# A change to a kernel

A Trainium2 kernel in raw Bass. Each change is traced through the code before it is run; then its result is given, and at the end why.

## The inputs

From the reference program:

~~~python
kernel_name = 'mk_hybrid_d1_jaxref_r8_817ec0'
~~~

The reference program's inputs, by name, type and shape:

~~~text
L0_attn_a_data: float32 [2, 512, 512]
L0_attn_a_mask: int32 [512, 512]
L0_attn_a_weight: float32 [512, 512]
L0_attn_a_bias: float32 [512]
L0_attn_b_in_proj_w: float32 [18560, 512]
L0_attn_b_conv_w: float32 [10240, 1, 4]
L0_attn_b_conv_b: float32 [10240]
L0_attn_b_dt_bias: float32 [128]
L0_attn_b_A_log: float32 [128]
L0_attn_b_D: float32 [128]
L0_attn_b_norm_w: float32 [8192]
L0_attn_b_out_proj_w: float32 [512, 8192]
L0_ffn_gate_w: int32 [512, 1792]
L0_ffn_gate_z: int32 [4, 1792]
L0_ffn_gate_s: float32 [4, 1792]
L0_ffn_up_w: int32 [512, 1792]
L0_ffn_up_z: int32 [4, 1792]
L0_ffn_up_s: float32 [4, 1792]
L0_ffn_down_w: int32 [1792, 512]
L0_ffn_down_z: int32 [14, 512]
L0_ffn_down_s: float32 [14, 512]
~~~

## The kernel

This version passes the check below. Parts that the changes do not touch are left out, as marked.

~~~python
from contextlib import ExitStack
import concourse.bass as bass
from concourse import mybir
P = 128
F32 = mybir.dt.float32
F32R = mybir.dt.float32r
BF16 = mybir.dt.bfloat16
I32 = mybir.dt.int32
ALU = mybir.AluOpType
ACT = mybir.ActivationFunctionType
AX_X = mybir.AxisListType.X
B, S, D = 2, 512, 512
T = B * S // P
KT = D // P
LN_EPS = 1e-5
BLK = 32
I = 1792
# ... lines 18 to 20 left out
H, HD, NS, CS = 128, 64, 128, 128
G = 8
INNER = H * HD
CONV = INNER + 2 * G * NS
GATE_T, X_T, B_T, C_T, DT_T = 0, INNER // P, 2 * INNER // P, 2 * INNER // P + G, 2 * INNER // P + 2 * G
TAPS = 4
CPB = S // CS
# ... lines 28 to 30 left out
PAIR = 2 * HD
JP = INNER // PAIR
K = B * JP
OFFC = CPB - 1
HALF = 4
TPS = CPB // HALF
PASSES = ((0, 0), (0, 1), (1, 0))
def build(nc, x_in, mask_t, wa_t, bias_a, w_in, conv_w, conv_b, dt_bias, a_log, d_res, norm_w, w_out,
          gu_w, gu_z, gu_s, dn_w, dn_z, dn_s, x_mid, e_t, a_parts, out):
    with ExitStack() as ctx:
        def sem(name):
            return ctx.enter_context(nc.semaphore(name))
        def scope():
            inner = ExitStack()
            def sb(name, shape, dt=F32):
                return inner.enter_context(nc.sbuf_tensor(name, shape, dt))
            return inner, sb
        def banks(name):
            inner = ExitStack()
            return inner, [inner.enter_context(nc.psum_tensor(f"{name}{i}", [P, 512], F32)) for i in range(8)]
        banks_ctx, bank = banks("bank")
        ident = ctx.enter_context(nc.sbuf_tensor("ident", [P, P], F32))
        tri = ctx.enter_context(nc.sbuf_tensor("tri", [P, P], F32))
        ones = ctx.enter_context(nc.sbuf_tensor("ones", [P, P], F32))
        consts_zero = sem("consts_zero")
        consts_ready = sem("consts_ready")
        class Norm:
            def __init__(self, name, sb, x, lnt):
                self.x, self.lnt = x, lnt
                self.stats = sb(name + "_stats", [P, T, 6])
                self.mv = sb(name + "_mv", [P, T, 2])
                self.rstd = sb(name + "_rstd", [P, T])
                self.xn = sb(name + "_xn", [P, 2, D])
                self.stats_done = sem(name + "_stats_done")
                self.std_done = sem(name + "_std_done")
                self.xn_done = sem(name + "_xn_done")
                self.turned = sem(name + "_turned")
                self.hi_done = sem(name + "_hi_done")
                self.lo_done = sem(name + "_lo_done")
        def norm_vector(dve, n, meanwhile=None):
# ... lines 71 to 96 left out
        def norm_tensor(pe, n):
            for t in range(T):
                pe.wait_ge(n.xn_done, t + 1)
                if t >= 2:
                    pe.wait_ge(n.lo_done, t - 1)
                for k in range(KT):
                    last = nc.tensor.transpose(bank[4 + t % 2][:, k * P:(k + 1) * P],
                                               n.xn[:, t % 2, k * P:(k + 1) * P], ident[:])
                last.then_inc(n.turned, 1)
        def norm_scalar(act, n, meanwhile=None):
            act.wait_ge(n.stats_done, 2 * T + 1)
            nc.scalar.activation(n.rstd[:], n.rstd[:], ACT.Sqrt).then_inc(n.std_done, 1)
            if meanwhile:
                meanwhile()
            for t in range(T):
                act.wait_ge(n.turned, t + 1)
                nc.scalar.activation(n.lnt[:, 0, :, t * P:(t + 1) * P],
                                     bank[4 + t % 2][:].rearrange("p (k c) -> p k c", k=KT),
                                     ACT.Copy).then_inc(n.hi_done, 1)
        x_sb_ctx = ExitStack()
        xr = x_sb_ctx.enter_context(nc.sbuf_tensor("xr", [P, T, D], F32))
        scope_a, sb = scope()
        lnt = sb("a_lnt", [P, 2, KT, T * P], F32R)
# ... lines 120 to 132 left out
        with nc.Block() as block:
            @block.sync
            def _(sp):
                sp.dma_start(xr[:], x_in.rearrange("(t p) d -> p t d", p=P)).then_inc(a_x, 16)
                sp.dma_start(mask_sb[:], mask_t).then_inc(a_w, 16)
                sp.dma_start(wa_raw[:], wa_t).then_inc(a_w, 16)
                sp.dma_start(bias_sb[:], bias_a.to_broadcast([P, D])).then_inc(a_w, 16)
# ... lines 140 to 182 left out
            def _(act):
                norm_scalar(act, na)
                act.wait_ge(wa_masked, 1)
                nc.scalar.activation(wa[:, 0], wa_raw[:], ACT.Copy).then_inc(wa_hi, 1)
            @block.tensor
            def _(pe):
# ... lines 189 to 194 left out
                pe.wait_ge(na.lo_done, T)
                for t in range(T):
                    if t >= 2:
                        pe.wait_ge(a_bias, t - 1)
                    for i, (k, (a, b)) in enumerate((k, ab) for k in range(KT) for ab in PASSES):
                        last = nc.tensor.matmul(bank[3 + t % 2][:], lnt[:, a, k, t * P:(t + 1) * P], wa[:, b, k],
# ... lines 201 to 207 stand in the diff
            gu_q = sb(name + "_gu_q", [P, 2, GU], I32)
            gu_zr = sb(name + "_gu_zr", [P, 2, GU], I32)
# ... lines 210 to 235 left out
            def load(sp, p, j):
# ... lines 237 to 242 left out
                sp.dma_start(dn_zr[:, j], row(dn_z).to_broadcast([P, D])).then_inc(dn_loaded[j], 16)
                sp.dma_start(dn_sr[:, j], row(dn_s).to_broadcast([P, D])).then_inc(dn_loaded[j], 16)
            with nc.Block() as block:
                @block.sync
                def _(sp):
                    for j in range(2):
                        load(sp, 0, j)
                    with sp.Fori(1, PAIRS) as p:
                        for j in range(2):
# ... lines 252 to 257 stand in the diff
                    sp.wait_ge(stored, 16 * T)
                @block.vector
                def _(dve):
# ... lines 261 to 288 left out
                    def body(p, last, first=False):
# ... lines 290 to 297 left out
                        if not last:
                            deq_gu(p + 1, 1)
                        for t in range(T):
# ... lines 301 to 306 stand in the diff
                    with dve.Fori(1, PAIRS - 1) as p:
                        body(p, False)
                    body(PAIRS - 1, True)
                @block.gpsimd
                def _(pool):
# ... lines 312 to 367 left out
                def _(pe):
                    def body(p, last, first=False):
# ... lines 370 to 386 left out
                        for t in range(T):
                            if t % 4 == 0:
                                pe.wait_ge(h_lo, 4 * p + (3 + t // 4))
                            if not (first and t < 4):
                                pe.wait_ge(res_done, T * p + (t - 3))
                            for i, (j, (a, b)) in enumerate((j, ab) for j in range(2) for ab in PASSES):
                                mm = nc.tensor.matmul(dn_bank[t % 4][:], h[:, j, a, t * P:(t + 1) * P], dn[:, j, b],
                                                      start=(i == 0), stop=(i == 5))
                            mm.then_inc(dn_mm, 1)
                    norm_tensor(pe, n)
                    body(0, False, True)
                    with pe.Fori(1, PAIRS - 1) as p:
# ... lines 399 to 573 stand in the diff
        gt = sb("gt", [P, 2, S])
        b_tok = sb("b_tok", [P, 2, OFFC * NS])
        a_left = sb("a_left", [P, 2, 2, S], BF16)
        a_right = sb("a_right", [P, 2, 2, S], BF16)
        ce = sb("ce", [P, 2, 2, OFFC * CS])
        em = sb("em", [P, 2, S])
        x_dt = sb("x_dt", [P, S])
# ... lines 581 to 589 stand in the diff
        a_zero, a_ones = sem("a_zero"), sem("a_ones")
        w_hi, w_lo, wo_hi, wo_lo = sem("w_hi"), sem("w_lo"), sem("wo_hi"), sem("wo_lo")
# ... lines 592 to 601 left out
        def need(eng, s, n):
            if n > 0:
                eng.wait_ge(s, n)
# ... lines 605 to 613 left out
        def units_of(k):
            if k < 0:
                return [("b", 0), ("c", 0), ("x", 0), ("z", 0)]
            return ([("x", k + 1), ("z", k + 1)] if k + 1 < K else []) + bc_units(k)
# ... lines 618 to 620 left out
        UNIT = {}
        CONVED = {}
        RINGED = {}
# ... lines 624 to 652 left out
            return [k - 2] if 2 <= k <= K + 1 else []
# ... lines 654 to 667 stand in the diff
                    sp.wait_ge(a_ones, 4)
                    need(sp, arg_mm, k - 1)
                    sp.dma_start(a_right[0:3, k % 2], a_parts[0:3, h:h + 2, b * S:(b + 1) * S])\
# ... lines 671 to 674 left out
                    sp.dma_start(ce[:, k % 2], e_t[h:h + 2, b * S + CS:(b + 1) * S]
                                 .rearrange("(o h) t -> o h t", o=1).to_broadcast([P, 2, OFFC * CS]))\
                        .then_inc(e_loaded[k % 2], 16)
# ... lines 678 to 686 stand in the diff
                        load_args(k + 1)
# ... lines 688 to 690 left out
            def _(pe):
                def ring_free(banked):
                    at = RINGED[banked] - 3
# ... lines 694 to 706 left out
                def project(unit):
                    u, b, dst = UNIT[unit], unit_batch(unit), ring_bank(unit)
                    ring_free(unit)
                    pe.wait_ge(w_lo, u + 1)
                    for i, (k, (wp, xp)) in enumerate((k, ab) for k in range(KT) for ab in PASSES):
                        mm = nc.tensor.matmul(dst[:], w_sb[:, u % WR, wp, k * P:(k + 1) * P],
                                              lnt[:, xp, k, b * S:(b + 1) * S],
                                              start=(i == 0), stop=(i == 3 * KT - 1))
                    mm.then_inc(prj_mm, 1)
                def gram(n):
# ... lines 717 to 725 left out
                    for c in range(OFFC):
                        mm = nc.tensor.transpose(dst[:, c * CS:(c + 1) * CS], bc[:, n % 2, 0, c * CS:(c + 1) * CS],
                                                 ident[:])
                    mm.then_inc(btok_mm, 1)
                def arguments(k):
                    pe.wait_ge(a_loaded[k % 2], 32 * (k // 2 + 1))
                    need(pe, em_done, k)
                    for h in range(2):
                        for c in range(CPB):
                            mm = nc.tensor.matmul(ARG[:, h, c * CS:(c + 1) * CS],
                                                  a_left[:, k % 2, h, c * CS:(c + 1) * CS],
                                                  a_right[:, k % 2, h, c * CS:(c + 1) * CS], start=True, stop=True)
# ... lines 738 to 743 stand in the diff
                        mm = nc.tensor.transpose(XT[:, c * CS:(c + 1) * CS], xc[:, k % 3, c * CS:(c + 1) * CS],
                                                 ident[:])
                    mm.then_inc(xt_mm, 1)
# ... lines 747 to 752 stand in the diff
                                              b_tok[:, k // QG % 2, c * NS:(c + 1) * NS],
                                              x_dec[:, c * PAIR:(c + 1) * PAIR], start=True, stop=True)
                    mm.then_inc(st_mm, 1)
                def outputs(k):
# ... lines 757 to 761 left out
                    for c in range(CPB):
                        for h in range(2):
                            at = (2 * c + h) * HD
# ... lines 765 to 774 left out
                    mm.then_inc(yt_mm, 1)
                def project_out(i, t):
                    dst = ring_bank(("out", (i, t)))
                    ring_free(("out", (i, t)))
                    pe.wait_ge(yg_lo, HALF * (i + 1))
                    pe.wait_ge(wo_lo, HALF * (i + 1))
                    for m, (j, (yp, wp)) in enumerate((j, ab) for j in range(HALF * i, HALF * (i + 1))
                                                      for ab in PASSES):
# ... lines 783 to 791 stand in the diff
                    if 1 <= k <= K:
# ... lines 793 to 807 left out
            def _(act):
                def w_high(unit):
                    u = UNIT[unit]
                    act.wait_ge(w_loaded[u % NR], 16 * (u // NR + 1))
                    need(act, prj_mm, u - WR + 1)
                    nc.scalar.activation(w_sb[:, u % WR, 0], w_raw[:, u % NR], ACT.Copy).then_inc(w_hi, 1)
# ... lines 814 to 850 left out
                def y_high(k):
                    act.wait_ge(yg_done, k + 1)
                    if k >= OR:
                        act.wait_ge(out_mm, CPB * ((k - OR) // HALF + 1))
                    nc.scalar.activation(ygs[:, k % OR, 0], sz[:, k % 3], ACT.Copy).then_inc(yg_hi, 1)
                def wo_high(j):
                    act.wait_ge(wo_loaded[j % 2], 16 * (j // 2 + 1))
# ... lines 858 to 875 stand in the diff
                        w_high(unit)
# ... lines 877 to 899 left out
            def _(dve):
# ... lines 901 to 914 left out
                def mask_gram(n):
                    dve.wait_ge(gram_mm, n + 1)
                    nc.vector.tensor_tensor(
                        gt[:, n % 2].rearrange("p (c l) -> p c l", l=CS),
                        ring_bank(("gram", n))[:].rearrange("p (c l) -> p c l", l=CS),
                        tri[:].rearrange("p (o l) -> p o l", o=1).to_broadcast([P, CPB, CS]),
                        ALU.mult).then_inc(gt_done, 1)
                def by_head(a, n):
# ... lines 923 to 928 stand in the diff
                                            by_head(dec_q[:, k, 0:OFFC], 2 * OFFC), ALU.mult)\
                        .then_inc(xdec_done, 1)
                    need(dve, yt_mm, k)
                    nc.vector.tensor_tensor(x_dt[:].rearrange("p (m q) -> p m q", q=HD),
                                            XT[:].rearrange("p (m q) -> p m q", q=HD),
# ... lines 934 to 939 stand in the diff
                        dve.wait_ge(st_part, (2 * OFFC - 2) * k + 2 * c - 1)
                        for h in range(2):
                            at = 2 * pair(k) + h
                            last = c == OFFC - 1 and h == 1
# ... lines 944 to 965 left out
                def gate(k):
# ... lines 967 to 973 left out
                    nc.vector.scalar_tensor_tensor(out=sz[:, k % 3], in0=y[:, k % 2],
                                                   scalar=nw[:, j:j + 1], in1=sz[:, k % 3],
                                                   op0=ALU.mult, op1=ALU.mult).then_inc(yg_done, 1)
                def y_low(k):
                    dve.wait_ge(yg_hi, k + 1)
                    nc.vector.tensor_tensor(ygs[:, k % OR, 1], sz[:, k % 3], ygs[:, k % OR, 0].bitcast(F32), ALU.subtract).then_inc(yg_lo, 1)
# ... lines 980 to 1000 stand in the diff
                    for i, t in out_tiles(k - 1):
# ... lines 1002 to 1018 left out
            def _(pool):
                def w_low(unit):
                    u = UNIT[unit]
                    pool.wait_ge(w_hi, u + 1)
                    nc.gpsimd.tensor_tensor(w_sb[:, u % WR, 1], w_raw[:, u % NR], w_sb[:, u % WR, 0].bitcast(F32),
                                            ALU.subtract).then_inc(w_lo, 1)
                def wo_low(j):
                    pool.wait_ge(wo_hi, j + 1)
                    nc.gpsimd.tensor_tensor(wo[:, j % WOR, 1], wo_raw[:, j % 2], wo[:, j % WOR, 0].bitcast(F32),
                                            ALU.subtract).then_inc(wo_lo, 1)
                def sum_squares(k):
                    part = ysq[:, batch(k) * S:(batch(k) + 1) * S]
# ... lines 1031 to 1038 stand in the diff
                        w_low(unit)
                    for j in wo_of(k):
# ... lines 1041 to 1049 left out
        banks_ctx, bank = banks("bank_e")
        scope_e, sb = scope()
# ... lines 1052 to 1055 left out
        with nc.Block() as block:
            @block.sync
            def _(sp):
                sp.dma_start(x_end[:], x_mid.rearrange("(t p) d -> p t d", p=P)).then_inc(e_x, 16)
            @block.tensor
            def _(pe):
                for t in range(T):
                    mm = nc.tensor.matmul(bank[0][:, t:t + 1], ysq[:, t * P:(t + 1) * P], ones[:, 0:1],
                                          start=True, stop=True)
                mm.then_inc(ssq_mm, 1)
            @block.vector
            def _(dve):
                dve.wait_ge(ssq_mm, 1)
                nc.vector.tensor_scalar(eps_row[:], bank[0][:, 0:T], 1.0 / INNER, LN_EPS, ALU.mult, ALU.add)\
                    .then_inc(mean_done, 1)
                dve.wait_ge(root_done, 1)
                nc.vector.reciprocal(eps_row[:], eps_row[:]).then_inc(factor_done, 1)
                dve.wait_ge(factor_done, 1)
                dve.wait_ge(e_x, 16)
                for t in range(T):
                    nc.vector.scalar_tensor_tensor(out=acc[:, t], in0=acc[:, t], scalar=eps_row[:, t:t + 1],
                                                   in1=x_end[:, t], op0=ALU.mult, op1=ALU.add).then_inc(e_done, 1)
                dve.wait_ge(e_done, T)
            @block.scalar
            def _(act):
                act.wait_ge(mean_done, 1)
# ... lines 1082 to 1087 stand in the diff
def kernel(**inputs):
    import numpy as np
# ... lines 1090 to 1101 left out
    data = get("attn_a_data")
# ... lines 1103 to 1107 left out
        "w_in": tiles(get("attn_b_in_proj_w").T, P),
# ... lines 1109 to 1125 left out
    x_mid = nc.dram_tensor("x_mid", (B * S, D), F32, kind="Internal").ap()
    e_t = nc.dram_tensor("e_t", (H, B * S), F32, kind="Internal").ap()
    a_parts = nc.dram_tensor("a_parts", (6, H, B * S), BF16, kind="Internal").ap()
# ... lines 1129 to 1132 left out
~~~

## The check

Each version is built for the chip and then run in the instruction-level simulator with its race detector on. The run must end, and the outputs must be finite and agree with the reference within bounds. A version can fail by a data race, a semaphore race, a deadlock, NaN or inf, wrong values, a read of memory that it has not written, or a refusal by the build. The simulator fills memory that was never written with NaN and refuses most reads of bytes that still belong to an earlier tile.

## Change 1, to the kernel above

~~~diff
--- before.py
+++ after.py
@@ -201,7 +201,7 @@
                                                 start=(i == 0), stop=(i == 3 * KT - 1))
                     last.then_inc(a_mm, 1)
         scope_a.close()
-        def ffn(name, xr, dst):
+        def ffn(name, xr, dst, also_load=None, also_after=None):
             inner, sb = scope()
             lnt = sb(name + "_lnt", [P, 2, KT, T * P], F32R)
             n = Norm(name + "_n", sb, xr, lnt)
@@ -252,6 +252,8 @@
                             sp.wait_ge(gu_deq, 2 * p + (j - 1))
                             sp.wait_ge(dn_deq, 2 * p + (j - 1))
                             load(sp, p, j)
+                    if also_load:
+                        also_load(sp)
                     for t in range(T):
                         sp.wait_ge(res_done, (PAIRS - 1) * T + t + 1)
                         sp.dma_start(dst[t * P:(t + 1) * P, :], xr[:, t]).then_inc(stored, 16)
@@ -301,6 +303,9 @@
                             dve.wait_ge(dn_mm, T * p + (t + 1))
                             nc.vector.tensor_tensor(xr[:, t], xr[:, t], dn_bank[t % 4][:], ALU.add)\
                                 .then_inc(res_done, 1)
+                            if last and also_after:
+                                dve.wait_ge(res_done, T * p + (t + 1))
+                                also_after(t)
                     norm_vector(dve, n, lambda: deq_gu(0, 0))
                     deq_gu(0, 1)
                     body(0, False, True)
@@ -399,175 +404,47 @@
                         body(p, False)
                     body(PAIRS - 1, True)
             inner.close()
-        ffn("f1", xr, x_mid)
+        NR, WR, WOR, OR = 2, 4, 2 * HALF - 1, 2 * HALF
+        early, sb = scope()
+        w_raw = sb("w_raw", [P, NR, KT * P])
+        w_sb = sb("w_sb", [P, WR, 2, KT * P], F32R)
+        wdt_raw = sb("wdt_raw", [P, KT * P])
+        cw = sb("cw", [P, CONV // P, TAPS])
+        cb = sb("cb", [P, CONV // P])
+        nw = sb("nw", [P, JP])
+        d_col = sb("d_col", [P, JP])
+        dtb_col = sb("dtb_col", [P, 1])
+        m_stats = sb("m_stats", [P, T, 6])
+        m_w, m_stats_done = sem("m_weights_loaded"), sem("m_stats_done")
+        w_loaded = [sem(f"w_loaded{j}") for j in range(NR)]
+        def load_early(sp):
+            sp.dma_start(cw[:], conv_w).then_inc(m_w, 16)
+            sp.dma_start(cb[:], conv_b).then_inc(m_w, 16)
+            sp.dma_start(nw[:], norm_w).then_inc(m_w, 16)
+            sp.dma_start(d_col[:], d_res).then_inc(m_w, 16)
+            sp.dma_start(dtb_col[:], dt_bias.rearrange("o h -> h o")).then_inc(m_w, 16)
+            sp.dma_start(wdt_raw[:], w_in[DT_T]).then_inc(m_w, 16)
+            sp.dma_start(w_raw[:, 0], w_in[B_T]).then_inc(w_loaded[0], 16)
+            sp.dma_start(w_raw[:, 1], w_in[C_T]).then_inc(w_loaded[1], 16)
+        def mixer_stats(t):
+            nc.vector.bn_stats(m_stats[:, t], xr[:, t]).then_inc(m_stats_done, 1)
+        ffn("f1", xr, x_mid, load_early, mixer_stats)
         acc = xr
         scope_m, sb = scope()
+        ysq = sb("ysq", [P, B * S])
+        eps_row = sb("eps_row", [P, T])
+        scope_s, sb = scope()
         lnt = sb("m_lnt", [P, 2, KT, T * P], F32R)
         dt_q = sb("dt_q", [P, K, CPB, 2])
         dec_q = sb("dec_q", [P, K, CPB, 2])
         e_last = sb("e_last", [P, T, H])
-        ysq = sb("ysq", [P, B * S])
-        eps_row = sb("eps_row", [P, T])
-        scope_p, sb = scope()
-        nm = Norm("m_n", sb, xr, lnt)
-        wdt_raw = sb("wdt_raw", [P, KT * P])
-        wdt = sb("wdt", [P, 2, KT * P], F32R)
-        dtb = sb("dtb", [P, H])
-        a_neg = sb("a_neg", [P, H])
-        pre = sb("pre", [P, T * H])
-        neg = sb("neg", [P, T * H])
-        a_dt = sb("a_dt", [P, T * H])
-        acs = sb("acs", [P, T, H])
-        dt = sb("dt", [P, T, H])
-        dt_dec = sb("dt_dec", [P, T, H])
-        turned = sb("turned", [P, B * S])
-        e_turned = sb("e_turned", [P, B * S])
-        rest = sb("rest", [P, B * S])
-        parts = sb("parts", [P, 6, B * S], BF16)
-        p_w = sem("p_w_loaded")
-        wdt_hi, wdt_lo, dt_mm, pre_done = sem("wdt_hi"), sem("wdt_lo"), sem("dt_mm"), sem("pre_done")
-        a_exp, sp_exp, sp_ln = sem("a_exp"), sem("sp_exp"), sem("sp_ln")
-        dt_done, adt_done, cum_mm, acs_done = sem("dt_done"), sem("adt_done"), sem("cum_mm"), sem("acs_done")
-        diff_done, last_exp, diff_exp = sem("diff_done"), sem("last_exp"), sem("diff_exp")
-        parts_done, parts_neg, acst_mm, turned_done = (sem("parts_done"), sem("parts_neg"), sem("acst_mm"),
-                                                       sem("turned_done"))
-        et_exp, neg_done = sem("et_exp"), sem("neg_done")
-        acc_zeroed, scratch_stored = sem("acc_zeroed"), sem("scratch_stored")
-        FL = T * H // 2
-        with nc.Block() as block:
-            @block.sync
-            def _(sp):
-                sp.dma_start(wdt_raw[:], w_in[DT_T]).then_inc(p_w, 16)
-                sp.dma_start(dtb[:], dt_bias.to_broadcast([P, H])).then_inc(p_w, 16)
-                sp.dma_start(a_neg[:], a_log.to_broadcast([P, H])).then_inc(p_w, 16)
-                sp.wait_ge(et_exp, 1)
-                sp.dma_start(e_t, e_turned[:]).then_inc(scratch_stored, 16)
-                for i in range(3):
-                    sp.wait_ge(parts_done, 2 * i + 1)
-                    sp.dma_start(a_parts[i], parts[:, i]).then_inc(scratch_stored, 16)
-                    sp.wait_ge(parts_neg, i + 1)
-                    sp.dma_start(a_parts[3 + i], parts[:, 3 + i]).then_inc(scratch_stored, 16)
-                sp.wait_ge(scratch_stored, 16 * 7)
-            @block.gpsimd
-            def _(pool):
-                nc.gpsimd.memset(ysq[:], 0.0).then_inc(acc_zeroed, 1)
-                pool.wait_ge(nm.xn_done, T)
-                nc.gpsimd.memset(acc[:], 0.0).then_inc(acc_zeroed, 1)
-            @block.vector
-            def _(dve):
-                norm_vector(dve, nm)
-                dve.wait_ge(wdt_hi, 1)
-                nc.vector.tensor_tensor(wdt[:, 1], wdt_raw[:], wdt[:, 0].bitcast(F32), ALU.subtract)\
-                    .then_inc(wdt_lo, 1)
-                for i in range(2):
-                    dve.wait_ge(dt_mm, 4 * i + 4)
-                    nc.vector.tensor_tensor(
-                        pre[:, i * FL:(i + 1) * FL].rearrange("p (t h) -> p t h", h=H),
-                        bank[2 + i][:].rearrange("p (t h) -> p t h", h=H),
-                        dtb[:].rearrange("p (o h) -> p o h", o=1).to_broadcast([P, T // 2, H]),
-                        ALU.add).then_inc(pre_done, 1)
-                dve.wait_ge(pre_done, 2)
-                nc.vector.tensor_scalar(neg[:], pre[:], -1.0, None, ALU.mult).then_inc(neg_done, 1)
-                dve.wait_ge(neg_done, 1)
-                nc.vector.tensor_tensor(neg[:], neg[:], pre[:], ALU.min).then_inc(neg_done, 1)
-                dve.wait_ge(sp_ln, 1)
-                nc.vector.scalar_tensor_tensor(out=dt[:].rearrange("p t h -> p (t h)"), in0=pre[:], scalar=0.0,
-                                               in1=neg[:], op0=ALU.max, op1=ALU.add).then_inc(dt_done, 1)
-                dve.wait_ge(dt_done, 1)
-                dve.wait_ge(a_exp, 1)
-                nc.vector.scalar_tensor_tensor(
-                    out=a_dt[:].rearrange("p (t h) -> p t h", h=H), in0=dt[:], scalar=-1.0,
-                    in1=a_neg[:].rearrange("p (o h) -> p o h", o=1).to_broadcast([P, T, H]),
-                    op0=ALU.mult, op1=ALU.mult).then_inc(adt_done, 1)
-                for i in range(2):
-                    dve.wait_ge(cum_mm, 2 * i + 1)
-                    nc.vector.tensor_copy(acs[:, 4 * i:4 * i + 4].rearrange("p t h -> p (t h)"), bank[4 + i][:])\
-                        .then_inc(acs_done, 1)
-                dve.wait_ge(acs_done, 2)
-                for i in range(2):
-                    dve.wait_ge(cum_mm, 2 * i + 2)
-                    nc.vector.tensor_tensor(neg[:, i * FL:(i + 1) * FL], bank[6 + i][:],
-                                            acs[:, 4 * i:4 * i + 4].rearrange("p t h -> p (t h)"),
-                                            ALU.subtract).then_inc(diff_done, 1)
-                dve.wait_ge(turned_done, 2)
-                for i in range(3):
-                    src = turned if i == 0 else rest
-                    nc.vector.tensor_copy(parts[:, i], src[:]).then_inc(parts_done, 1)
-                    dve.wait_ge(parts_done, 2 * i + 1)
-                    if i < 2:
-                        nc.vector.tensor_tensor(rest[:], src[:], parts[:, i], ALU.subtract).then_inc(parts_done, 1)
-                        dve.wait_ge(parts_done, 2 * i + 2)
-                    nc.vector.tensor_scalar(parts[:, 3 + i], parts[:, i], -1.0, None, ALU.mult)\
-                        .then_inc(parts_neg, 1)
-                dve.wait_ge(diff_exp, 1)
-                nc.vector.tensor_tensor(dt_dec[:].rearrange("p t h -> p (t h)"), neg[:],
-                                        dt[:].rearrange("p t h -> p (t h)"), ALU.mult).then_inc(dt_done, 1)
-                dve.wait_ge(dt_done, 2)
-                for b in range(B):
-                    for dst, src in ((dt_q, dt), (dec_q, dt_dec)):
-                        nc.vector.tensor_copy(dst[:, b * JP:(b + 1) * JP],
-                                              src[:, b * CPB:(b + 1) * CPB].rearrange("p c (j h) -> p j c h", h=2))
-            @block.scalar
-            def _(act):
-                act.wait_ge(p_w, 48)
-                nc.scalar.activation(wdt[:, 0], wdt_raw[:], ACT.Copy).then_inc(wdt_hi, 1)
-                norm_scalar(act, nm)
-                nc.scalar.activation(a_neg[:], a_neg[:], ACT.Exp).then_inc(a_exp, 1)
-                act.wait_ge(neg_done, 2)
-                nc.scalar.activation(neg[:], neg[:], ACT.Exp).then_inc(sp_exp, 1)
-                act.wait_ge(sp_exp, 1)
-                nc.scalar.activation(neg[:], neg[:], ACT.Ln, bias=1.0).then_inc(sp_ln, 1)
-                act.wait_ge(diff_done, 2)
-                for i in range(2):
-                    nc.scalar.activation(e_last[:, 4 * i:4 * i + 4].rearrange("p t h -> p (t h)"), bank[6 + i][:],
-                                         ACT.Exp).then_inc(last_exp, 1)
-                for i in range(2):
-                    act.wait_ge(acst_mm, i + 1)
-                    nc.scalar.activation(turned[:, i * 512:(i + 1) * 512], bank[i][:], ACT.Copy)\
-                        .then_inc(turned_done, 1)
-                act.wait_ge(turned_done, 2)
-                nc.scalar.activation(e_turned[:], turned[:], ACT.Exp).then_inc(et_exp, 1)
-                nc.scalar.activation(neg[:], neg[:], ACT.Exp).then_inc(diff_exp, 1)
-            @block.tensor
-            def _(pe):
-                norm_tensor(pe, nm)
-                pe.wait_ge(nm.lo_done, T)
-                pe.wait_ge(wdt_lo, 1)
-                for t in range(T):
-                    for i, (k, (a, b)) in enumerate((k, ab) for k in range(KT) for ab in PASSES):
-                        mm = nc.tensor.matmul(bank[2 + t // 4][:, (t % 4) * P:(t % 4 + 1) * P],
-                                              lnt[:, a, k, t * P:(t + 1) * P], wdt[:, b, k * P:(k + 1) * P],
-                                              start=(i == 0), stop=(i == 3 * KT - 1))
-                    mm.then_inc(dt_mm, 1)
-                pe.wait_ge(adt_done, 1)
-                for i in range(2):
-                    nc.tensor.matmul(bank[4 + i][:], tri[:], a_dt[:, i * FL:(i + 1) * FL], start=True, stop=True)\
-                        .then_inc(cum_mm, 1)
-                    nc.tensor.matmul(bank[6 + i][:], ones[:], a_dt[:, i * FL:(i + 1) * FL], start=True, stop=True)\
-                        .then_inc(cum_mm, 1)
-                for i in range(2):
-                    pe.wait_ge(acs_done, i + 1)
-                    for t in range(4):
-                        mm = nc.tensor.transpose(bank[i][:, t * P:(t + 1) * P], acs[:, 4 * i + t], ident[:])
-                    mm.then_inc(acst_mm, 1)
-        scope_p.close()
         banks_ctx.close()
-        scope_s, sb = scope()
         psum = ExitStack()
         RING = [psum.enter_context(nc.psum_tensor(f"ring{i}", [P, 512], F32)) for i in range(3)]
         ARG = psum.enter_context(nc.psum_tensor("arg", [P, 2, S], F32))
         XT = psum.enter_context(nc.psum_tensor("xt", [P, S], F32))
         ST = psum.enter_context(nc.psum_tensor("st", [P, S], F32))
         YT = psum.enter_context(nc.psum_tensor("yt", [P, S], F32))
-        NR, WR, WOR, OR = 2, 4, 2 * HALF - 1, 2 * HALF
-        w_raw = sb("w_raw", [P, NR, KT * P])
-        w_sb = sb("w_sb", [P, WR, 2, KT * P], F32R)
-        wo_raw = sb("wo_raw", [P, 2, D])
-        wo = sb("wo", [P, WOR, 2, D], F32R)
-        cw = sb("cw", [P, CONV // P, TAPS])
-        cb = sb("cb", [P, CONV // P])
-        nw = sb("nw", [P, JP])
-        d_col = sb("d_col", [P, JP])
         xc = sb("xc", [P, 3, S])
         sz = sb("sz", [P, 3, S])
         bc = sb("bc", [P, 2, 2, S])
@@ -581,9 +458,39 @@
         x_dec = sb("x_dec", [P, OFFC * PAIR])
         state = sb("state", [P, OFFC, PAIR])
         y = sb("y", [P, 2, S])
+        scope_p, sbp = scope()
+        m_mv = sbp("m_mv", [P, T, 2])
+        m_rstd = sbp("m_rstd", [P, T])
+        m_xn = sbp("m_xn", [P, 4, D])
+        wdt = sbp("wdt", [P, 2, KT * P], F32R)
+        pre = sbp("pre", [P, B * S])
+        low = sbp("low", [P, B * S])
+        dt_h = sbp("dt_h", [P, B * S])
+        a_dt = sbp("a_dt", [P, B, CPB * H])
+        cum = sbp("cum", [P, T, CS])
+        diff = sbp("diff", [P, T, CS])
+        dec_h = sbp("dec_h", [P, B * S])
+        e_cum = sbp("e_cum", [P, B * S])
+        rest = sbp("rest", [P, B * S])
+        parts = sbp("parts", [P, 6, B * S], BF16)
+        e_end = sbp("e_end", [P, T])
+        a_neg = sbp("a_neg", [P, H])
+        scope_p.close()
+        wo_raw = sb("wo_raw", [P, 2, D])
+        wo = sb("wo", [P, WOR, 2, D], F32R)
         ygs = sb("ygs", [P, OR, 2, S], F32R)
-        m_w = sem("m_weights_loaded")
-        w_loaded = [sem(f"w_loaded{j}") for j in range(NR)]
+        LN_BANK = [XT, ST, YT] + RING + [XT, ST]
+        m_root = sem("m_root")
+        m_xn_done, m_turned, m_hi, m_lo = sem("m_xn_done"), sem("m_turned"), sem("m_hi"), sem("m_lo")
+        a_in, wdt_hi, wdt_lo = sem("a_log_loaded"), sem("wdt_hi"), sem("wdt_lo")
+        dt_mm, pre_done = sem("dt_mm"), sem("pre_done")
+        softplus, dt_done, dtt_mm = sem("softplus"), sem("dt_done"), sem("dtt_mm")
+        adt_done, cum_mm, cum_done = sem("adt_done"), sem("cum_mm"), sem("cum_done")
+        diff_done, cum_exp, dec_done = sem("diff_done"), sem("cum_exp"), sem("dec_done")
+        dect_mm, decq_done = sem("dect_mm"), sem("decq_done")
+        diag_done, last_mm, last_done = sem("diag_done"), sem("last_mm"), sem("last_done")
+        parts_done, parts_neg = sem("parts_done"), sem("parts_neg")
+        acc_zeroed, scratch_stored = sem("acc_zeroed"), sem("scratch_stored")
         wo_loaded = [sem(f"wo_loaded{j}") for j in range(2)]
         a_loaded = [sem(f"a_loaded{j}") for j in range(2)]
         e_loaded = [sem(f"e_loaded{j}") for j in range(2)]
@@ -654,14 +561,12 @@
         with nc.Block() as block:
             @block.sync
             def _(sp):
-                sp.dma_start(cw[:], conv_w).then_inc(m_w, 16)
-                sp.dma_start(cb[:], conv_b).then_inc(m_w, 16)
-                sp.dma_start(nw[:], norm_w).then_inc(m_w, 16)
-                sp.dma_start(d_col[:], d_res).then_inc(m_w, 16)
                 def load_units(k):
                     for unit in units_of(k):
                         u = UNIT[unit]
-                        need(sp, w_lo, u - NR + 1)
+                        if u < NR:
+                            continue
+                        sp.wait_ge(w_lo, u - NR + 1)
                         sp.dma_start(w_raw[:, u % NR], w_in[w_tile(unit)]).then_inc(w_loaded[u % NR], 16)
                 def load_args(k):
                     b, h = batch(k), 2 * pair(k)
@@ -678,9 +583,18 @@
                 def load_out(j):
                     need(sp, wo_lo, j - 1)
                     sp.dma_start(wo_raw[:, j % 2], w_out[pair(j)]).then_inc(wo_loaded[j % 2], 16)
+                sp.dma_start(a_neg[:], a_log.to_broadcast([P, H])).then_inc(a_in, 16)
                 load_units(-1)
+                load_units(0)
+                sp.wait_ge(cum_exp, 2)
+                sp.dma_start(e_t, e_cum[:]).then_inc(scratch_stored, 16)
+                for i in range(3):
+                    sp.wait_ge(parts_done, 2 * i + 1)
+                    sp.dma_start(a_parts[i], parts[:, i]).then_inc(scratch_stored, 16)
+                    sp.wait_ge(parts_neg, i + 1)
+                    sp.dma_start(a_parts[3 + i], parts[:, 3 + i]).then_inc(scratch_stored, 16)
+                sp.wait_ge(scratch_stored, 16 * 7)
                 load_args(0)
-                load_units(0)
                 for k in range(K + 1):
                     load_units(k + 1)
                     if k + 1 < K:
@@ -738,6 +652,8 @@
                     mm.then_inc(arg_mm, 1)
                 def turn_x(k):
                     pe.wait_ge(silu_x, k + 1)
+                    if k == 0:
+                        pe.wait_ge(decq_done, B)
                     need(pe, xdec_done, k)
                     need(pe, xdt_done, k)
                     for c in range(CPB):
@@ -747,6 +663,8 @@
                 def states(k):
                     pe.wait_ge(xdec_done, k + 1)
                     pe.wait_ge(btok_done, k // QG + 1)
+                    if k == 0:
+                        pe.wait_ge(last_done, B)
                     need(pe, st_done, k)
                     for c in range(OFFC):
                         mm = nc.tensor.matmul(ST[:, c * PAIR:(c + 1) * PAIR],
@@ -783,9 +701,66 @@
                         mm = nc.tensor.matmul(dst[:], ygs[:, j % OR, yp, t * P:(t + 1) * P], wo[:, j % WOR, wp],
                                               start=(m == 0), stop=(m == 3 * HALF - 1))
                     mm.then_inc(out_mm, 1)
-                for unit in units_of(-1):
-                    project(unit)
+                def turn_norm(t):
+                    pe.wait_ge(m_xn_done, t + 1)
+                    if t >= 6:
+                        pe.wait_ge(m_lo, t - 5)
+                    for k in range(KT):
+                        mm = nc.tensor.transpose(LN_BANK[t][:, k * P:(k + 1) * P], m_xn[:, t % 4, k * P:(k + 1) * P],
+                                                 ident[:])
+                    mm.then_inc(m_turned, 1)
+                def project_dt(b):
+                    pe.wait_ge(m_lo, 4 * b + 4)
+                    pe.wait_ge(wdt_lo, 1)
+                    for i, (k, (wp, xp)) in enumerate((k, ab) for k in range(KT) for ab in PASSES):
+                        mm = nc.tensor.matmul(ARG[:, b], wdt[:, wp, k * P:(k + 1) * P], lnt[:, xp, k, b * S:(b + 1) * S],
+                                              start=(i == 0), stop=(i == 3 * KT - 1))
+                    mm.then_inc(dt_mm, 1)
+                def turn_dt():
+                    pe.wait_ge(dt_done, 1)
+                    for b in range(B):
+                        for c in range(CPB):
+                            at = b * S + c * CS
+                            mm = nc.tensor.transpose((XT, ST)[b][:, c * H:(c + 1) * H], dt_h[:, at:at + CS], ident[:])
+                        mm.then_inc(dtt_mm, 1)
+                def cumulate():
+                    for b in range(B):
+                        pe.wait_ge(adt_done, b + 1)
+                        for c in range(CPB):
+                            mm = nc.tensor.matmul(ARG[:, b, c * CS:(c + 1) * CS], a_dt[:, b, c * H:(c + 1) * H], tri[:],
+                                                  start=True, stop=True)
+                        mm.then_inc(cum_mm, 1)
+                def spread_last():
+                    pe.wait_ge(diag_done, 1)
+                    pe.wait_ge(adt_done, 2 * B)
+                    for b in range(B):
+                        nc.tensor.matmul((ST, YT)[b][:], ones[:],
+                                         pre[:, b * S:(b + 1) * S],
+                                         start=True, stop=True).then_inc(last_mm, 1)
+                def turn_dec():
+                    pe.wait_ge(dec_done, 1)
+                    for b in range(B):
+                        need(pe, decq_done, b)
+                        for c in range(CPB):
+                            at = b * S + c * CS
+                            mm = nc.tensor.transpose(XT[:, c * H:(c + 1) * H], dec_h[:, at:at + CS],
+                                                     ident[:])
+                        mm.then_inc(dect_mm, 1)
+                for t in range(6):
+                    turn_norm(t)
+                project_dt(0)
+                turn_norm(6)
+                turn_norm(7)
+                project_dt(1)
+                project(("b", 0))
+                project(("c", 0))
+                project(("x", 0))
+                turn_dt()
+                project(("z", 0))
+                cumulate()
                 gram(0)
+                spread_last()
+                turn_dec()
                 for k in range(STEPS):
                     if k + 1 < K:
                         project(("x", k + 1))
@@ -858,18 +833,49 @@
                     if j >= WOR:
                         act.wait_ge(out_mm, CPB * ((j - WOR) // HALF + 1))
                     nc.scalar.activation(wo[:, j % WOR, 0], wo_raw[:, j % 2], ACT.Copy).then_inc(wo_hi, 1)
-                act.wait_ge(m_w, 64)
-                for unit in units_of(-1):
-                    w_high(unit)
+                def norm_high(t):
+                    act.wait_ge(m_turned, t + 1)
+                    nc.scalar.activation(lnt[:, 0, :, t * P:(t + 1) * P],
+                                         LN_BANK[t][:].rearrange("p (k c) -> p k c", k=KT), ACT.Copy).then_inc(m_hi, 1)
+                act.wait_ge(m_w, 96)
+                nc.scalar.activation(wdt[:, 0], wdt_raw[:], ACT.Copy).then_inc(wdt_hi, 1)
+                act.wait_ge(m_stats_done, 2 * T + 1)
+                nc.scalar.activation(m_rstd[:], m_rstd[:], ACT.Sqrt).then_inc(m_root, 1)
+                w_high(("b", 0))
+                for t in range(T):
+                    norm_high(t)
+                    if t == 1:
+                        w_high(("c", 0))
+                act.wait_ge(a_in, 16)
+                nc.scalar.activation(a_neg[:], a_neg[:], ACT.Exp).then_inc(softplus, 1)
+                w_high(("x", 0))
+                act.wait_ge(pre_done, B + 1)
+                nc.scalar.activation(low[:], low[:], ACT.Exp).then_inc(softplus, 1)
+                w_high(("z", 0))
                 tap(("b", 0))
+                act.wait_ge(softplus, 2)
+                nc.scalar.activation(low[:], low[:], ACT.Ln, bias=1.0).then_inc(softplus, 1)
                 tap(("c", 0))
+                w_high(("x", 1))
                 tap(("x", 0))
+                for b in range(B):
+                    act.wait_ge(cum_mm, b + 1)
+                    nc.scalar.activation(cum[:, b * CPB:(b + 1) * CPB].rearrange("p c l -> p (c l)"), ARG[:, b], ACT.Copy)\
+                        .then_inc(cum_done, 1)
+                act.wait_ge(cum_done, B)
+                nc.scalar.activation(e_end[:], cum[:, :, CS - 1], ACT.Exp).then_inc(cum_exp, 1)
+                nc.scalar.activation(e_cum[:], cum[:].rearrange("p c l -> p (c l)"), ACT.Exp).then_inc(cum_exp, 1)
+                act.wait_ge(diff_done, 1)
+                nc.scalar.activation(diff[:], diff[:], ACT.Exp).then_inc(cum_exp, 1)
+                w_high(("z", 1))
                 activate_z(0)
-                for unit in units_of(0):
-                    w_high(unit)
                 activate_bc(0)
                 activate_x(0)
                 copy_btok(0)
+                for b in range(B):
+                    act.wait_ge(last_mm, b + 1)
+                    nc.scalar.activation(e_last[:, b * CPB:(b + 1) * CPB].rearrange("p c h -> p (c h)"), (ST, YT)[b][:],
+                                         ACT.Copy).then_inc(last_done, 1)
                 for k in range(STEPS):
                     ahead = units_of(k + 1)
                     for unit in ahead[0:1]:
@@ -923,6 +929,9 @@
                     return a.rearrange("p c (h o) -> p (c h) o", o=1).to_broadcast([P, n, HD])
                 def scale_x(k):
                     dve.wait_ge(xt_mm, k + 1)
+                    if k == 0:
+                        dve.wait_ge(adt_done, 2 * B)
+                        dve.wait_ge(decq_done, B)
                     need(dve, st_mm, k)
                     nc.vector.tensor_tensor(x_dec[:].rearrange("p (m q) -> p m q", q=HD),
                                             XT[:, 0:OFFC * PAIR].rearrange("p (m q) -> p m q", q=HD),
@@ -934,6 +943,8 @@
                                             by_head(dt_q[:, k], 2 * CPB), ALU.mult).then_inc(xdt_done, 1)
                 def carry(k):
                     dve.wait_ge(st_mm, k + 1)
+                    if k == 0:
+                        dve.wait_ge(last_done, B)
                     need(dve, yt_mm, k)
                     nc.vector.tensor_copy(state[:, 0], ST[:, 0:PAIR]).then_inc(st_part, 1)
                     for c in range(1, OFFC):
@@ -980,21 +991,73 @@
                 def accumulate(i, t):
                     at = batch(HALF * i) * CPB + t
                     dve.wait_ge(out_mm, CPB * i + t + 1)
+                    if i == 0:
+                        dve.wait_ge(acc_zeroed, 2)
                     if i > 0:
                         dve.wait_ge(acc_done, CPB * (i - 1) + t + 1)
                     nc.vector.tensor_tensor(acc[:, at], acc[:, at], ring_bank(("out", (i, t)))[:], ALU.add)\
                         .then_inc(acc_done, 1)
-                nc.vector.memset(a_left[:].bitcast(F32), 0.0).then_inc(a_zero, 1)
-                nc.vector.memset(a_right[:].bitcast(F32), 0.0).then_inc(a_zero, 1)
-                dve.wait_ge(a_zero, 2)
-                for j in range(2):
-                    nc.vector.memset(a_left[0:3, j], 1.0).then_inc(a_ones, 1)
-                    nc.vector.memset(a_right[32:35, j], 1.0).then_inc(a_ones, 1)
-                dve.wait_ge(m_w, 64)
+                def norm_low(t):
+                    dve.wait_ge(m_hi, t + 1)
+                    nc.vector.tensor_tensor(lnt[:, 1, :, t * P:(t + 1) * P],
+                                            LN_BANK[t][:].rearrange("p (k c) -> p k c", k=KT),
+                                            lnt[:, 0, :, t * P:(t + 1) * P].bitcast(F32), ALU.subtract).then_inc(m_lo, 1)
+                dve.wait_ge(m_stats_done, T)
+                for t in range(T):
+                    nc.vector.bn_aggr(m_mv[:, t], m_stats[:, t]).then_inc(m_stats_done, 1)
+                dve.wait_ge(m_stats_done, 2 * T)
+                nc.vector.tensor_scalar(m_rstd[:], m_mv[:, :, 1], LN_EPS, None, ALU.add).then_inc(m_stats_done, 1)
+                dve.wait_ge(m_root, 1)
+                nc.vector.reciprocal(m_rstd[:], m_rstd[:]).then_inc(m_stats_done, 1)
+                dve.wait_ge(m_stats_done, 2 * T + 2)
+                for t in range(T):
+                    if t >= 4:
+                        dve.wait_ge(m_turned, t - 3)
+                    nc.vector.tensor_scalar(m_xn[:, t % 4], xr[:, t], m_mv[:, t, 0:1], m_rstd[:, t:t + 1],
+                                            ALU.subtract, ALU.mult).then_inc(m_xn_done, 1)
+                    if t >= 2:
+                        norm_low(t - 2)
+                norm_low(T - 2)
+                norm_low(T - 1)
+                for b in range(B):
+                    dve.wait_ge(dt_mm, b + 1)
+                    nc.vector.tensor_scalar(pre[:, b * S:(b + 1) * S], ARG[:, b], dtb_col[:], None, ALU.add)\
+                        .then_inc(pre_done, 1)
+                dve.wait_ge(pre_done, B)
+                nc.vector.scalar_tensor_tensor(out=low[:], in0=pre[:], scalar=-1.0, in1=pre[:], op0=ALU.mult,
+                                               op1=ALU.min).then_inc(pre_done, 1)
                 conv(("b", 0))
+                dve.wait_ge(softplus, 3)
+                nc.vector.scalar_tensor_tensor(out=dt_h[:], in0=pre[:], scalar=0.0, in1=low[:], op0=ALU.max,
+                                               op1=ALU.add).then_inc(dt_done, 1)
+                for b in range(B):
+                    dve.wait_ge(dtt_mm, b + 1)
+                    nc.vector.scalar_tensor_tensor(
+                        out=a_dt[:, b].rearrange("p (c h) -> p c h", h=H),
+                        in0=(XT, ST)[b][:].rearrange("p (c h) -> p c h", h=H), scalar=-1.0,
+                        in1=a_neg[:].rearrange("p (o h) -> p o h", o=1).to_broadcast([P, CPB, H]),
+                        op0=ALU.mult, op1=ALU.mult).then_inc(adt_done, 1)
+                for b in range(B):
+                    nc.vector.tensor_copy(dt_q[:, b * JP:(b + 1) * JP],
+                                          (XT, ST)[b][:].rearrange("p (c j h) -> p j c h", c=CPB, h=2)).then_inc(adt_done, 1)
                 conv(("c", 0))
+                dve.wait_ge(cum_done, B)
+                nc.vector.tensor_tensor(diff[:], cum[:, :, CS - 1:CS].to_broadcast([P, T, CS]), cum[:],
+                                        ALU.subtract).then_inc(diff_done, 1)
+                for i in range(3):
+                    src = cum[:].rearrange("p c l -> p (c l)") if i == 0 else rest[:]
+                    nc.vector.tensor_copy(parts[:, i], src).then_inc(parts_done, 1)
+                    dve.wait_ge(parts_done, 2 * i + 1)
+                    if i < 2:
+                        nc.vector.tensor_tensor(rest[:], src, parts[:, i], ALU.subtract).then_inc(parts_done, 1)
+                        dve.wait_ge(parts_done, 2 * i + 2)
+                    nc.vector.tensor_scalar(parts[:, 3 + i], parts[:, i], -1.0, None, ALU.mult).then_inc(parts_neg, 1)
                 conv(("x", 0))
                 mask_gram(0)
+                for b in range(B):
+                    dve.wait_ge(dect_mm, b + 1)
+                    nc.vector.tensor_copy(dec_q[:, b * JP:(b + 1) * JP],
+                                          XT[:].rearrange("p (c j h) -> p j c h", c=CPB, h=2)).then_inc(decq_done, 1)
                 for k in range(STEPS + 1):
                     if 2 <= k <= K + 1:
                         y_low(k - 2)
@@ -1031,8 +1094,31 @@
                     pool.wait_ge(y2_done, k + 1)
                     need(pool, ysq_done, k)
                     nc.gpsimd.tensor_tensor(part, part, y[:, k % 2], ALU.add).then_inc(ysq_done, 1)
-                for unit in units_of(-1) + units_of(0):
-                    w_low(unit)
+                nc.gpsimd.memset(a_left[:].bitcast(F32), 0.0).then_inc(a_zero, 1)
+                nc.gpsimd.memset(a_right[:].bitcast(F32), 0.0).then_inc(a_zero, 1)
+                pool.wait_ge(wdt_hi, 1)
+                nc.gpsimd.tensor_tensor(wdt[:, 1], wdt_raw[:], wdt[:, 0].bitcast(F32), ALU.subtract).then_inc(wdt_lo, 1)
+                w_low(("b", 0))
+                pool.wait_ge(a_zero, 2)
+                for j in range(2):
+                    nc.gpsimd.memset(a_left[0:3, j], 1.0).then_inc(a_ones, 1)
+                    nc.gpsimd.memset(a_right[32:35, j], 1.0).then_inc(a_ones, 1)
+                w_low(("c", 0))
+                w_low(("x", 0))
+                w_low(("z", 0))
+                w_low(("x", 1))
+                nc.gpsimd.memset(ysq[:], 0.0).then_inc(acc_zeroed, 1)
+                pool.wait_ge(cum_exp, 1)
+                pool.wait_ge(dt_done, 1)
+                nc.gpsimd.tensor_tensor(pre[:].rearrange("p (c h) -> p c h", h=H), ident[:].rearrange("p (o h) -> p o h", o=1).to_broadcast([P, T, H]),
+                                        e_end[:].rearrange("p (c o) -> p c o", o=1).to_broadcast([P, T, H]),
+                                        ALU.mult).then_inc(diag_done, 1)
+                pool.wait_ge(cum_exp, 3)
+                nc.gpsimd.tensor_tensor(dec_h[:], diff[:].rearrange("p c l -> p (c l)"), dt_h[:], ALU.mult)\
+                    .then_inc(dec_done, 1)
+                w_low(("z", 1))
+                nc.gpsimd.memset(acc[:], 0.0).then_inc(acc_zeroed, 1)
+                pool.wait_ge(acc_zeroed, 2)
                 for k in range(STEPS):
                     ahead = units_of(k + 1)
                     for unit in ahead[0:1]:
@@ -1082,6 +1168,7 @@
                 nc.scalar.activation(eps_row[:], eps_row[:], ACT.Sqrt).then_inc(root_done, 1)
         scope_e.close()
         scope_m.close()
+        early.close()
         ffn("f2", acc, out)
         x_sb_ctx.close()
         banks_ctx.close()
~~~

### Trace

1. The hunks, in order.
- 201: `ffn` gains `also_load` and `also_after`.
- 252: SP calls `also_load` before the stores of `xr`.
- 301: DVE waits `res_done`, then calls `also_after(t)` on the last trip.
- 399: new scope `early` (`w_raw`, `w_sb`, `cw`, `dtb_col`, `m_stats` and others); the prologue block is deleted; `scope_s` opens earlier.
- 581: `scope_p` is allocated and closed, then `wo_raw`, `wo`, `ygs`; `LN_BANK`; new semaphores.
- 654, 678: SP skips units with `u < NR`, loads `a_neg`, stores `e_t` and `a_parts`.
- 738, 747: PE waits at `k == 0`.
- 783: PE prologue on XT, ST, YT, RING, ARG.
- 858: ACT prologue; `m_w` target 96.
- 923, 934, 980: DVE waits and prologue; `dve.wait_ge(m_w, 64)` is removed.
- 1031: the memsets move to Pool; new Pool products.
- 1082: `early.close()`.

2. FFN hooks. On the last trip `res_done` reaches `T*p + t + 1` after the add into `xr[:, t]`, and `bn_stats` waits for that value. The SP store only reads `xr[:, t]`. `load_early` gives `m_w` six DMAs, 96, matching `act.wait_ge(m_w, 96)`. Whether `u = 0, 1` are units b and c rests on the `UNIT` table, which is left out; `units_of(-1)` lists them first.

3. Counts on `m_stats_done`: 8 from `bn_stats`, 16 after `bn_aggr`, 17 after the eps add (ACT waits `2*T+1`), 18 after the reciprocal. All increments come from DVE, with waits between the groups. `softplus`: 1 `a_neg`, 2 exp, 3 ln, ACT only. `pre_done`: 2, then 3. `adt_done`: 2 products, 2 copies. `cum_exp`: 1, 2, 3. `acc_zeroed`: 2, Pool only. `scratch_stored`: 7 × 16. Each wait value can be reached.

4. Readers of the early loads. FFN f1 has no printed wait on `m_w` or `w_loaded`. DVE reads `dtb_col` after `dt_mm`, which follows `wdt_lo`, `wdt_hi` and ACT's wait for 96, so the chain holds. `cw`, `nw` and `d_col` are read later on DVE, behind the same chain.

5. Norm banks. `LN_BANK` is XT, ST, YT, R0, R1, R2, XT, ST. For t = 6 PE waits `m_lo >= 1`, the DVE read of tile 0 in XT. For t = 7 it waits `m_lo >= 2`. `norm_low` waits `m_hi`, so ACT and DVE take each bank in turn. `m_xn[:, t % 4]` at t = 4 waits `m_turned >= 1`. A cycle? `project_dt(0)` needs `m_lo >= 4`; DVE issues `norm_low(3)` at t = 5, which needs only `m_turned >= 2` and `m_hi >= 4`. At t = 6 and 7 DVE needs `m_turned` 3, 4 and `m_hi` 5, 6, all issued before `project_dt(0)`. `project_dt(1)` waits `m_lo >= 8`, which frees RING, XT and ST for what follows.

6. ARG reuse. `cumulate` waits `adt_done`, which follows `dt_done` and the DVE reads of ARG (`pre_done`). `arguments(0)` waits `a_loaded`; SP loads these after `cum_exp >= 2`, which follows `cum_done >= 2`. ACT has finished with ARG by then.

7. XT, ST, YT reuse. `spread_last` waits `adt_done >= 4`, covering the `dt_q` copies from XT and ST; `turn_dec` comes behind that wait. Its b = 1 trip waits `decq_done >= 1`. `turn_x(0)` waits `decq_done >= 2` and `states(0)` waits `last_done >= 2`. `outputs(0)` writes YT; its waits are left out, and it plausibly follows `states(0)`.

8. `pre` overwritten by Pool: it waits `dt_done >= 1`, after the last DVE read. `diff`: DVE writes, ACT waits `diff_done`, Pool waits `cum_exp >= 3`. `acc` is `xr`: the memset follows `w_low(("z", 1))` and `cum_exp`, far behind the `m_xn` reads, and f1 ended on `stored`. Pool touches SBUF only.

9. Deadlock across the prologues. SP's `load_units(0)` needs `w_lo` 3 and 4 for x1 and z1; Pool supplies both before its `cum_exp` waits. ACT `w_high(("x", 1))`, u = 4, needs `prj_mm >= 1`. `tap(("x", 0))` needs the third projection, issued before `turn_dt`. `project(("z", 0))` reuses ring slot 0, freed by the consumer of b0, issued early. `gram(0)` needs `activate_bc(0)`, which ACT issues after `diff_done`; DVE gives that after `conv(("c", 0))`, before `mask_gram(0)`. `copy_btok(0)` needs `btok_mm`; where PE issues it (inside `gram`, by the line order) is partly left out. No printed cycle appears.

10. Space, KiB per partition. `xr` 16, constants 1.5, `early` about 4 + 16 + 2 + 2.3 = 24, `ysq` 4, `lnt` 32, `dt_q` and `dec_q` 8, `e_last` 4, `xc` to `y` about 6 + 6 + 8 + 4 + 3 + 4 + 4 + 6 + 4 + 2 + 1.5 + 1.5 + 4 = 54 plus any left-out lines. That is about 144. `scope_p` is 8 + 4 + 36 + 12 + 0.6, about 61. `wo_raw`, `wo`, `ygs` are 4 + 28 + 32 = 64. Stacked, the sum would be near 269, above 224, so the close exists so that these three reuse the bytes of `scope_p`; the peak is then about 208 of 224 active, with the reserve not fixed by the printed lines.

11. The aliasing. Is a tile of `scope_p` still in use when its bytes are rewritten? In allocation order `wo_raw` (first 4 KiB) lies over `m_mv`, `m_rstd` and the start of `m_xn`; `wo` (4 to 32) over the rest of `m_xn`, `wdt`, `pre`, `low`, `dt_h`, `a_dt`, `cum`; `ygs` (32 to 64) over `diff`, `dec_h`, `rest`, `parts`, `a_neg`. `load_out` is issued after `sp.wait_ge(scratch_stored, 16 * 7)`, which follows `parts`, `cum` and so all norm work. `wo_high` follows `wo_loaded` and, on ACT, `last_mm >= 2`, so PE has read `pre`; `cum` is done by the store chain. `wo[:, 3]` at about 16 to 20 KiB and `wo[:, 4]` at 20 to 24 cover `low` and `dt_h`; Pool's `dec_h` product reads `dt_h`, and slots j = 3, 4 are written several trips into the loop, behind chains through `decq_done` whose links are left out. `ygs` is written at `y_high(0)`, after `gate(0)`, downstream of `scale_x(0)` and its `decq_done` wait. Each `scope_p` tile is written under its own name before it is read.

12. Values. `cum` is `a_dt.T @ tri`, with h on partitions, the transpose of the old `tri.T @ a_dt`. `diff` is last minus cum. `ones.T @ pre` with `pre[p, c, h] = ident[p, h] * e_end[p, c]` puts `e_end[h, c]` on every partition, as `e_last` needs. The `(c j h)` rearrange matches the old `dt_q` layout. Two open questions remain: four `start=True` matmuls share a bank in `cumulate`, harmless since none accumulates; and the `dt_q` copy for b = 1 reads ST right behind DVE reads only.

13. Weighing. No printed line gives a certain fault. The possible ones, in order: a build refusal from space near the limit or from instructions naming tiles after `scope_p.close()`; a race on the aliased bytes through a link left out; `wo_high(0)` timing. The riskiest new access is the write of `wo_raw` and `wo` over `scope_p`, closed by `sp.wait_ge(scratch_stored, 16 * 7)`, `act.wait_ge(last_mm, b + 1)` and, for `dt_h`, the chains through `decq_done`. A pass is forecast, with moderate confidence.

Verdict before the run: it passes the check (chance of passing: 60 in 100).

### Result

The version failed with a data race.

~~~text
RaceCondition: Serialization hazard (Pool instruction with Q7 core 2 writing SBUF partitions 32-47 then Pool instruction with Q7 core 0 writing SBUF partitions 32-47): the earlier instruction is Pool instruction #48 and engine Pool is only synchronized with Pool instructions through #46 when the current instruction issues; two Q7 cores both reading, or both writing, the same 16 SBUF partitions at the same time can corrupt data and hang the Pool engine (seen on trn2 hardware). Make the Pool engine wait for the earlier instruction's completion before it issues the current one.
Earlier instruction:
I-23507 :  PL TensorTensor wait:S[w_hi]>=1 out=[dt.float32r@w_sb_set+512:[[4096, 128], [1, 512]]] in=[dt.float32@w_raw_set:[[1024, 128], [1, 512]], dt.float32@w_sb_set:[[4096, 128], [1, 512]]] op=AluOpType.subtract  update:S[w_lo]++1
Current instruction:
I-23510 :  PL Memset out=[dt.bfloat16@a_right_set+65536:[[2048, 3], [1, 1024]]] mode=Const constant=16256  update:S[a_ones]++1
~~~

## Trying a fix

The message sets Pool #48, `w_low(("b", 0))`, whose core 2 writes partitions 32-47, against `nc.gpsimd.memset(a_right[32:35, j], 1.0)` at j = 0: offset 65536 = 32 rows of 2048. Cores are counted from the operand's start, so core 0 does that memset. Its only preceding wait, `pool.wait_ge(a_zero, 2)`, reaches the zero memsets, #46; the `wdt` subtract, #47, and #48 stay open. Moving the ones memsets from DVE to Pool set this off. Pool must first wait `w_lo >= 1`. The reverse order has the same slip: `w_low(("c", 0))` gives partitions 32-47 back to core 2 with both `a_right` memsets open, so it must follow `a_ones >= 4`. Waits at these two places keep the memsets on Pool and the order intact.

~~~diff
--- before.py
+++ after.py
@@ -1101,7 +1101,9 @@
                 w_low(("b", 0))
                 pool.wait_ge(a_zero, 2)
+                pool.wait_ge(w_lo, 1)
                 for j in range(2):
                     nc.gpsimd.memset(a_left[0:3, j], 1.0).then_inc(a_ones, 1)
                     nc.gpsimd.memset(a_right[32:35, j], 1.0).then_inc(a_ones, 1)
+                pool.wait_ge(a_ones, 4)
                 w_low(("c", 0))
                 w_low(("x", 0))
~~~

`w_lo` reaches 1 on completion of #48, and the four ones memsets bring `a_ones` to exactly 4, so both changes of core on partitions 32-47 are ordered. Both waits depend on Pool instructions already issued and add no cycle, count or byte. The ones memsets among themselves all run on core 0. The risk left is a second fault in the long prologue that this early stop hid, such as a race on aliased `scope_p` bytes or a left-out ring wait. A pass is more likely than not. Chance of passing: 73 in 100.

The patched version passed the check.

The run confirms that the race is gone and that no other fault shows in the simulator; the patched version was not run on a chip. Pool gives up the overlap of the ones memsets with the subtracts beside them; nothing of the change is undone. No run tested `pool.wait_ge(a_ones, 4)` alone. "Its only preceding wait" is false: `pool.wait_ge(wdt_hi, 1)` and the `w_hi` wait also precede the memset, but they wait on ACT's increments.

## Why change 1 failed

The deciding rule comes from the message: two Q7 cores must not both read, or both write, the same 16 partitions at once, even in different tensors. The Trainium skill, "GPSIMD Engine Reference", agrees that consecutive Pool instructions are no barrier between cores. In the passing kernel these memsets ran on VectorE, so no Q7 core was involved. The message reports corruption and hangs on trn2.

The trace in hindsight. Step 1 noted "the memsets move to Pool", and no later step visited them. Step 8 closed Pool with "Pool touches SBUF only", checking memory legality and cross-engine waits, and assumed without checking that Pool's own instructions need no ordering where their bytes differ. Step 13's "No printed line gives a certain fault" was false: the Pool prologue was printed in full.

Step 10's `scope_p` sum holds: the nine four-KiB tiles `pre`, `low`, `dt_h`, `a_dt`, `cum`, `diff`, `dec_h`, `e_cum`, `rest` give 36, so 61 stands, but step 11 omits `e_cum` and `e_end` under `ygs`. The risks that step 13 ranked (space, aliasing after `scope_p.close()`) stand unchanged in the patched version, which passed.

To carry over. When Pool instructions start at different partitions, check each against every other Pool instruction that may still be open beside it, before and after. Where two different Q7 cores would both read, or both write, the same 16 partitions, even in different tensors, Pool must first wait for the earlier instruction's completion; program order does not hold the Q7 cores apart.
